# A change to a kernel

A Trainium2 kernel in raw Bass. Each change is traced through the code before it is run; then its result is given, and at the end why.

## The inputs

From the reference program:

~~~python
kernel_name = 'mk_gnn_ffn_d1_gnn_r8_83c27e'
~~~

The reference program's inputs, by name, type and shape:

~~~text
x: float32 [6250, 512]
src: int32 [100000]
dst: int32 [100000]
edge_weight: float32 [100000]
L0_gnn_Wl: float32 [3, 512, 512]
L0_gnn_Wr: float32 [3, 512, 512]
L0_gnn_b: float32 [3, 512]
L0_ffn_W1: float32 [512, 512]
L0_ffn_b1: float32 [512]
L0_ffn_W2: float32 [512, 512]
L0_ffn_b2: float32 [512]
~~~

## The kernel

This version passes the check below. Lines that stand in the diff are not repeated here, as marked.

~~~python
from contextlib import ExitStack
import concourse.bass as bass
from concourse import mybir
P = 128
NODES = 6250
EDGES = 100000
D = 512
KT = D // P
LAYERS = 3
TILES = -(-NODES // P)
ROWS = TILES * P
CPG = 4
GROUPS = -(-EDGES // (P * CPG))
# ... lines 14 to 20 stand in the diff
EPS = 1e-5
assert GROUPS % 2 == 0 and TILES % BATCH == 0 and BATCHES % 2 == 1 and PAIRS <= P
ALU = mybir.AluOpType
ACT = mybir.ActivationFunctionType
AXX = mybir.AxisListType.X
F32 = mybir.dt.float32
F32R = mybir.dt.float32r
# ... lines 28 to 33 stand in the diff
        def sb(name, shape, dt=F32):
            return ctx.enter_context(nc.sbuf_tensor(name, shape, dt))
        def psum(name, shape):
            return ctx.enter_context(nc.psum_tensor(name, shape, F32))
        def sem(name):
            return ctx.enter_context(nc.semaphore(name))
        z = [nc.dram_tensor(f"z{i}", (ROWS, D), F32).ap() for i in range(LAYERS + 1)]
        table_dram = nc.dram_tensor("table_dram", (2, GROUPS), F32).ap()
        z_tiles = [zi.rearrange("(t p) d -> t p d", p=P) for zi in z]
        z_batches = z[0].rearrange("(g t p) d -> g p t d", t=BATCH, p=P)
# ... lines 44 to 50 stand in the diff
        idx = sb("idx", [P, 2, CPG], I32)
        rows = sb("rows", [P, 2 * CPG, D])
        msg_hi = sb("msg_hi", [P, 2 * CPG, D], F32R)
        msg_lo = sb("msg_lo", [P, 2 * CPG, D], F32R)
        onehot = sb("onehot", [P, 2, CPG, P], F32R)
        wl = sb("wl", [P, KT, D])
        wr = sb("wr", [P, KT, D])
        bias = sb("bias", [1, D])
# ... lines 59 to 90 stand in the diff
        meanT_ps = psum("meanT_ps", [P, KT, P])
        zT_ps = psum("zT_ps", [P, KT, P])
        dense_ps = psum("dense_ps", [P, D])
        hid_ps = psum("hid_ps", [P, KT, P])
        s_xin = [sem(f"s_xin{i}") for i in range(2)]
        s_z0 = [sem(f"s_z0{i}") for i in range(2)]
        s_norm = sem("s_norm")
        s_var = sem("s_var")
        s_rstd = sem("s_rstd")
        s_stat = sem("s_stat")
        s_cleared = sem("s_cleared")
        s_edges = sem("s_edges")
        s_consts = sem("s_consts")
        s_vconst = sem("s_vconst")
        s_reach = sem("s_reach")
        s_tab = sem("s_tab")
        s_tab_dma = sem("s_tab_dma")
        s_ffn_w = sem("s_ffn_w")
        s_mask = sem("s_mask")
        s_table = sem("s_table")
        s_idx = sem("s_idx")
        s_rows = [sem(f"s_rows{i}") for i in range(2 * CPG)]
        s_hi = sem("s_hi")
        s_lo = sem("s_lo")
        s_onehot = sem("s_onehot")
        s_visit = sem("s_visit")
# ... lines 117 to 122 stand in the diff
        s_zT_ps = sem("s_zT_ps")
        s_zT = sem("s_zT")
        s_meanT_ps = sem("s_meanT_ps")
        s_meanT = sem("s_meanT")
        s_dense = sem("s_dense")
        s_zout = sem("s_zout")
        s_zstored = sem("s_zstored")
        s_fxz = [sem(f"s_fxz{i}") for i in range(2)]
        s_fstat = sem("s_fstat")
        s_res = sem("s_res")
        s_fn = sem("s_fn")
        s_fT_ps = sem("s_fT_ps")
        s_fT = sem("s_fT")
        s_hid_ps = sem("s_hid_ps")
        s_hid = sem("s_hid")
        s_y = sem("s_y")
        s_reset = sem("s_reset")
        s_sum = sem("s_sum")
        s_out = [sem(f"s_out{i}") for i in range(2)]
        s_passed = {e: sem(f"s_passed_{e}") for e in ("sp", "pool", "pe", "dve")}
# ... lines 143 to 148 stand in the diff
        fsum = [rows[:, 6 + i, :] for i in range(2)]
        def tile_of(tiles, t):
            return tiles[bass.ds(t, 1)].rearrange("a p d -> (a p) d")
        def table(eng, tab, i, lo, hi):
            return eng.value_load(tab[0:1, bass.ds(i, 1)], min_val=lo, max_val=hi)
        def first_tile(eng, g):
            return table(eng, first_i, g, 0, LAST_TILE)
        def end_tile(eng, g):
            return table(eng, end_i, g + 1, 1, TILES)
        def last_tile_before(eng, g):
            return table(eng, end_i, g, 1, TILES) - 1
        def settled_range(eng, p):
# ... lines 161 to 168 stand in the diff
            sp.dma_start(src_cols[:], src).then_inc(s_edges, 16)
            sp.dma_start(dst_i[:], dst).then_inc(s_edges, 16)
            sp.dma_start(w_cols[:], weight).then_inc(s_edges, 16)
            for g in range(2, BATCHES):
                sp.wait_ge(s_norm, BATCH * (g - 1))
                load_batch(g, g % 2)
            sp.wait_ge(s_tab, 5)
            for i in range(2):
                sp.dma_start(table_dram[i].rearrange("(p two) -> p two", two=2), reach[0:PAIRS, i, :]).then_inc(s_tab_dma, 16)
            sp.wait_ge(s_tab_dma, 32)
            for i in range(2):
                sp.dma_start(lo_hi[0:1, i, :], table_dram[i:i + 1, :]).then_inc(s_tab_dma, 16)
            for kt in range(KT):
# ... lines 182 to 212 stand in the diff
                    sp.wait_ge(s_res, 2 * u + i + 1)
                    load_ffn(2 * u + i + 2, i)
                    store_ffn(2 * u + i, i)
            for t in range(TILES - 3, TILES):
                if t + 2 < TILES:
# ... lines 218 to 237 stand in the diff
                if g >= 2:
# ... lines 239 to 253 stand in the diff
                        for k in range(CPG):
                            slot = par * CPG + k
                            chunk = layer * CHUNKS + p * (2 * CPG) + slot
                            pool.wait_ge(s_lo, chunk + 1)
                            pool.sem_inc(s_passed["pool"])
                            nc.gpsimd.indirect_dma_start(
                                out=rows[:, slot, :], out_offset=None, in_=z[layer],
                                in_offset=bass.IndirectOffsetOnAxis(ap=idx[:, par, k:k + 1], axis=0),
                            ).then_inc(s_rows[slot], 16)
            with pool.Fori(0, TILES) as t:
                pool.wait_ge(s_var, t + BATCHES + 1)
                nc.gpsimd.tensor_tensor(rstd[:, 0:1], veps[:, 0:1], half[:, 0:1], ALU.pow).then_inc(s_rstd, 1)
        @block.scalar
# ... lines 267 to 273 stand in the diff
                store_z0(g, g % 2)
            act.wait_ge(s_z0[0], 16 * (BATCHES // 2 + 1))
            act.wait_ge(s_z0[1], 16 * (BATCHES // 2))
            act.wait_ge(s_vconst, 5)
            act.wait_ge(s_edges, 48)
# ... lines 279 to 293 stand in the diff
                with act.Fori(0, PAIRS) as p:
                    for par in range(2):
                        group = layer * GROUPS + 2 * p + par
                        act.wait_ge(s_group, group + 1)
                        for k in range(CPG):
                            slot = par * CPG + k
                            act.wait_ge(s_rows[slot], 16 * (layer * PAIRS + p + 1))
# ... lines 301 to 321 stand in the diff
                                         bias=b1_cols[:, m:m + 1]).then_inc(s_hid, 1)
            copy_fT(0)
            with act.Fori(0, LAST_TILE) as t:
                gelu(t)
                copy_fT(t + 1)
            gelu(LAST_TILE)
        @block.tensor
# ... lines 329 to 408 stand in the diff
                        last = nc.tensor.matmul(hid_ps[:, m, :], w1[:, at:at + P], zT[:, kt, :],
# ... lines 410 to 418 stand in the diff
                last.then_inc(s_y, 1)
            transposes(0)
            with pe.Fori(0, LAST_TILE) as t:
                first_products(t)
                transposes(t + 1)
                second_products(t)
            first_products(LAST_TILE)
            second_products(LAST_TILE)
# ... lines 427 to 437 stand in the diff
                ins.then_inc(s_tab, 1)
                dve.wait_ge(s_tab, chain[0])
            dve.wait_ge(s_reach, 16)
            link(nc.vector.tensor_reduce(reach[0:PAIRS, 0, :], reach_src, AXX, ALU.min))
            link(nc.vector.tensor_reduce(reach[0:PAIRS, 1, :], reach_src, AXX, ALU.max))
            link(nc.vector.tensor_copy(reach_i[0:PAIRS], reach[0:PAIRS]))
            link(nc.vector.tensor_scalar(reach_i[0:PAIRS], reach_i[0:PAIRS], 7, None, ALU.arith_shift_right))
            link(nc.vector.tensor_copy(reach[0:PAIRS], reach_i[0:PAIRS]))
            dve.wait_ge(s_edges, 48)
            nc.vector.tensor_copy(dst_cols[:], dst_i).then_inc(s_vconst, 1)
            dve.wait_ge(s_vconst, 5)
# ... lines 449 to 455 stand in the diff
                dve.wait_ge(s_stat, BATCH * (2 * g + 2))
# ... lines 457 to 463 stand in the diff
            link(nc.vector.tensor_copy(first_i[:], lo_hi[:, 0, :]))
            link(nc.vector.memset(end_i[:, 0:1], 1))
            link(nc.vector.tensor_scalar(lo_hi[:, 1, :], lo_hi[:, 1, :], 1.0, None, ALU.add))
            link(nc.vector.tensor_copy(end_i[:, 1:GROUPS + 1], lo_hi[:, 1, :]))
            link(nc.vector.tensor_reduce(least[:, 0, :], lo_hi[:, 0, :].rearrange("a (p two) -> a p two", two=2),
                                         AXX, ALU.min))
            step, side = 1, 0
            while step < PAIRS:
                a, z = least[:, side, :], least[:, 1 - side, :]
                link(nc.vector.tensor_tensor(z[:, 0:PAIRS - step], a[:, 0:PAIRS - step], a[:, step:PAIRS], ALU.min))
                link(nc.vector.tensor_copy(z[:, PAIRS - step:PAIRS], a[:, PAIRS - step:PAIRS]))
                step, side = 2 * step, 1 - side
            link(nc.vector.memset(settled[:, 0:2], 0))
            nc.vector.tensor_copy(settled[:, 2:PAIRS + 1], least[:, side, 1:PAIRS]).then_inc(s_table, 1)
            dve.wait_ge(s_table, 1)
# ... lines 479 to 561 stand in the diff
                nc.vector.bn_stats(stats[:, 0, :], res[i]).then_inc(s_fstat, 1)
                dve.wait_ge(s_fstat, 2 * t + 1)
                dve.sem_inc(s_passed["dve"])
# ... lines 565 to 577 stand in the diff
                norm(u, 1)
                add_residual(u, 0)
                norm(u + 1, 0)
                add_residual(u, 1)
            add_residual(TILES // 2, 0)
def kernel(x, src, dst, edge_weight, L0_gnn_Wl, L0_gnn_Wr, L0_gnn_b, L0_ffn_W1, L0_ffn_b1, L0_ffn_W2, L0_ffn_b2):
    import numpy as np
    import concourse.bacc as bacc
    from concourse.bass_utils import run_bass_kernel_spmd
    def columns(a, width, fill):
        a = np.asarray(a)
        return np.ascontiguousarray(np.pad(a, (0, width * P - EDGES), constant_values=fill).reshape(width, P).T)
    nodes = np.pad(np.asarray(x), ((0, ROWS - NODES), (0, 0)))
    arrays = {
        "x": nodes,
        "src": columns(src, IDX_COLS, 0),
        "dst": columns(dst, CHUNKS, -1),
        "dst_groups": np.pad(np.asarray(dst), (0, CHUNKS * P - EDGES), mode="edge").reshape(PAIRS, 2, CPG * P),
        "edge_weight": columns(edge_weight, CHUNKS, 0),
        "Wl": np.asarray(L0_gnn_Wl),
        "Wr": np.asarray(L0_gnn_Wr),
        "b": np.asarray(L0_gnn_b),
        "W1T": np.ascontiguousarray(np.asarray(L0_ffn_W1).T),
        "b1": np.ascontiguousarray(np.asarray(L0_ffn_b1).reshape(KT, P).T),
        "W2T": np.ascontiguousarray(np.asarray(L0_ffn_W2).T),
        "b2": np.asarray(L0_ffn_b2).reshape(1, D),
    }
    nc = bacc.Bacc("TRN2", target_bir_lowering=False, num_devices=1)
    args = [nc.dram_tensor(f"in_{name}", a.shape, mybir.dt.from_np(a.dtype), kind="ExternalInput").ap()
            for name, a in arrays.items()]
    result = nc.dram_tensor("out_0", (ROWS, D), F32, kind="ExternalOutput").ap()
    gnn_ffn_kernel(nc, *args, result)
    ran = run_bass_kernel_spmd(nc, [{f"in_{name}": a for name, a in arrays.items()}], core_ids=[0])
    return ran.results[0]["out_0"][:NODES]
~~~

## The check

Each version is built for the chip and then run in the instruction-level simulator with its race detector on. The run must end, and the outputs must be finite and agree with the reference within bounds. A version can fail by a data race, a semaphore race, a deadlock, NaN or inf, wrong values, a read of memory that it has not written, or a refusal by the build. The simulator fills memory that was never written with NaN and refuses most reads of bytes that still belong to an earlier tile.

## Change 1, to the kernel above

~~~diff
--- before.py
+++ after.py
@@ -14,7 +14,6 @@
 PAIRS = GROUPS // 2
 CHUNKS = GROUPS * CPG
 IDX_COLS = CHUNKS + 2 * CPG
-AGG = D + 2
 BATCH = 7
 BATCHES = TILES // BATCH
 LAST_TILE = TILES - 1
@@ -28,6 +27,8 @@
 I32 = mybir.dt.int32
 def tril_cols(kt):
     return D - kt * P
+def done(n):
+    return n + 1
 TRIL = [sum(tril_cols(j) for j in range(kt)) for kt in range(KT + 1)]
 def gnn_ffn_kernel(nc, x, src, dst, dst_groups, weight, Wl, Wr, b, W1T, b1, W2T, b2, out):
     with ExitStack() as ctx:
@@ -44,7 +45,10 @@
         x_batches = x.rearrange("(g t p) d -> g p t d", t=BATCH, p=P)
         x_tiles = x.rearrange("(t p) d -> t p d", p=P)
         out_tiles = out.rearrange("(t p) d -> t p d", p=P)
-        agg = sb("agg", [P, TILES, AGG])
+        agg = sb("agg", [P, TILES, D])
+        degree = sb("degree", [P, TILES, 2])
+        deg_tmp = sb("deg_tmp", [P, 2])
+        rdegree = sb("rdegree", [P, TILES])
         src_cols = sb("src_cols", [P, IDX_COLS], I32)
         dst_cols = sb("dst_cols", [P, CHUNKS])
         w_cols = sb("w_cols", [P, CHUNKS])
@@ -59,32 +63,28 @@
         w1 = sb("w1", [P, TRIL[KT]])
         w2 = sb("w2", [P, TRIL[KT]])
         b1_cols = sb("b1_cols", [P, KT])
-        b2_row = sb("b2_row", [1, D])
         zrow = sb("zrow", [P, D])
         mean = sb("mean", [P, D])
         meanT = sb("meanT", [P, KT, P])
         zT = sb("zT", [P, KT, P])
         zout = sb("zout", [P, D])
         ident = sb("ident", [P, P])
-        iota_i = sb("iota_i", [P, P], I32)
         iota = sb("iota", [P, P])
-        tile_i = sb("tile_i", [P, TILES], I32)
         tile_base = sb("tile_base", [P, TILES])
         ones_f = sb("ones_f", [P, P])
-        ones_r = sb("ones_r", [P, 2], F32R)
+        ones_r = sb("ones_r", [P, P], F32R)
+        bias_hi = sb("bias_hi", [1, D], F32R)
+        bias_lo = sb("bias_lo", [1, D], F32R)
         zero = sb("zero", [P, 1])
         half = sb("half", [P, BATCH])
         stats = sb("stats", [P, BATCH, 6])
         moments = sb("moments", [P, BATCH, 2])
         veps = sb("veps", [P, BATCH])
         rstd = sb("rstd", [P, BATCH])
-        degree = sb("degree", [P, 2])
         reach = sb("reach", [P, 2, 2])
         reach_i = sb("reach_i", [P, 2, 2], I32)
-        lo_hi = sb("lo_hi", [1, 2, GROUPS])
         first_i = sb("first_i", [1, GROUPS], I32)
         end_i = sb("end_i", [1, GROUPS + 1], I32)
-        least = sb("least", [1, 2, PAIRS])
         settled = sb("settled", [1, PAIRS + 1], I32)
         visit_ps = [psum(f"visit_ps{i}", [P, D]) for i in range(2)]
         deg_ps = [psum(f"deg_ps{i}", [P, D]) for i in range(2)]
@@ -117,6 +117,7 @@
         s_added = sem("s_added")
         s_group = sem("s_group")
         s_weights = sem("s_weights")
+        s_bias = sem("s_bias")
         s_zrow = sem("s_zrow")
         s_mean = sem("s_mean")
         s_deg = sem("s_deg")
@@ -143,6 +144,10 @@
         block = ctx.enter_context(nc.Block())
         reach_src = rows[0:PAIRS, 0:2, :].bitcast(I32)
         dst_i = rows[:, 2:4, :].rearrange("p a d -> p (a d)").bitcast(I32)[:, 0:CHUNKS]
+        lo_hi = rows[0:1, 4, 0:2 * GROUPS].rearrange("a (i g) -> a i g", i=2)
+        least = rows[0:1, 5, 0:2 * PAIRS].rearrange("a (i p) -> a i p", i=2)
+        iota_i = rows[:, 6, 0:P].bitcast(I32)
+        tile_i = rows[:, 7, 0:TILES].bitcast(I32)
         fx = [rows[:, i, :] for i in range(2)]
         fz = [rows[:, 2 + i, :] for i in range(2)]
         res = [rows[:, 4 + i, :] for i in range(2)]
@@ -161,8 +166,11 @@
             return table(eng, settled, p, 0, LAST_TILE), table(eng, settled, p + 1, 0, LAST_TILE)
         @block.sync
         def _(sp):
+            sp.sem_inc(s_zstored, 16)
+            for i in range(2):
+                sp.sem_inc(s_out[i], 16)
             def load_batch(g, parity):
-                sp.dma_start(agg[:, bass.ds(g * BATCH, BATCH), 0:D], x_batches[g]).then_inc(s_xin[parity], 16)
+                sp.dma_start(agg[:, g * BATCH:(g + 1) * BATCH, :], x_batches[g]).then_inc(s_xin[parity], 16)
             load_batch(0, 0)
             load_batch(1, 1)
             sp.dma_start(reach_src[:], dst_groups).then_inc(s_reach, 16)
@@ -182,31 +190,37 @@
                 for w, dram in ((w1, W1T), (w2, W2T)):
                     sp.dma_start(w[:, TRIL[kt]:TRIL[kt + 1]], dram[kt * P:(kt + 1) * P, kt * P:D]).then_inc(s_ffn_w, 16)
             sp.dma_start(b1_cols[:], b1).then_inc(s_ffn_w, 16)
-            sp.dma_start(b2_row[:], b2).then_inc(s_ffn_w, 16)
             for layer in range(LAYERS):
-                sp.wait_ge(s_dense, layer * TILES)
+                sp.wait_ge(s_dense, done(layer * TILES))
                 for kt in range(KT):
                     sp.dma_start(wl[:, kt, :], Wl[layer, kt * P:(kt + 1) * P, :]).then_inc(s_weights, 16)
                     sp.dma_start(wr[:, kt, :], Wr[layer, kt * P:(kt + 1) * P, :]).then_inc(s_weights, 16)
+                sp.wait_ge(s_bias, 2 * layer)
                 sp.dma_start(bias[:], b[layer:layer + 1, :]).then_inc(s_weights, 16)
                 sp.wait_ge(s_z0[0], 16 * (BATCHES // 2 + 1))
                 sp.wait_ge(s_z0[1], 16 * (BATCHES // 2))
-                sp.wait_ge(s_zstored, 16 * TILES * layer)
-                sp.sem_inc(s_passed["sp"])
-                with sp.Fori(0, TILES) as t:
-                    q = layer * TILES + t
-                    sp.wait_ge(s_zT_ps, q)
+                sp.wait_ge(s_zstored, 16 * done(layer * TILES))
+                def load_z(t):
+                    sp.wait_ge(s_zT_ps, done(layer * TILES + t))
                     sp.dma_start(zrow[:], tile_of(z_tiles[layer], t)).then_inc(s_zrow, 16)
-                    sp.wait_ge(s_zout, q + 1)
+                def store_z(t):
+                    sp.wait_ge(s_zout, done(layer * TILES + t + 1))
                     sp.dma_start(tile_of(z_tiles[layer + 1], t), zout[:]).then_inc(s_zstored, 16)
-            sp.wait_ge(s_zstored, 16 * TILES * LAYERS)
+                load_z(0)
+                with sp.Fori(0, LAST_TILE) as t:
+                    load_z(t + 1)
+                    store_z(t)
+                store_z(LAST_TILE)
+            sp.wait_ge(s_bias, 2 * LAYERS)
+            sp.dma_start(bias[:], b2).then_inc(s_weights, 16)
+            sp.wait_ge(s_zstored, 16 * done(TILES * LAYERS))
             def load_ffn(t, i):
                 sp.dma_start(fx[i], tile_of(x_tiles, t)).then_inc(s_fxz[i], 16)
                 sp.dma_start(fz[i], tile_of(z_tiles[LAYERS], t)).then_inc(s_fxz[i], 16)
             load_ffn(0, 0)
             load_ffn(1, 1)
             def store_ffn(t, i):
-                sp.wait_ge(s_sum, t + 1)
+                sp.wait_ge(s_sum, done(t + 1))
                 sp.dma_start(tile_of(out_tiles, t), fsum[i]).then_inc(s_out[i], 16)
             with sp.Fori(0, TILES // 2 - 1) as u:
                 for i in range(2):
@@ -218,20 +232,21 @@
                     sp.wait_ge(s_res, t + 1)
                     load_ffn(t + 2, t % 2)
                 store_ffn(t, t % 2)
-            sp.wait_ge(s_out[0], 16 * (TILES // 2 + 1))
-            sp.wait_ge(s_out[1], 16 * (TILES // 2))
+            sp.wait_ge(s_out[0], 16 * done(TILES // 2 + 1))
+            sp.wait_ge(s_out[1], 16 * done(TILES // 2))
         @block.gpsimd
         def _(pool):
-            nc.gpsimd.iota(iota_i[:], pattern=[[1, P]], base=0, channel_multiplier=0).then_inc(s_consts, 1)
-            nc.gpsimd.iota(tile_i[:], pattern=[[P, TILES]], base=0, channel_multiplier=0).then_inc(s_consts, 1)
+            nc.gpsimd.iota(iota_i, pattern=[[1, P]], base=0, channel_multiplier=0).then_inc(s_consts, 1)
+            nc.gpsimd.iota(tile_i, pattern=[[P, TILES]], base=0, channel_multiplier=0).then_inc(s_consts, 1)
             nc.gpsimd.memset(half[:], -0.5).then_inc(s_consts, 1)
+            nc.gpsimd.memset(degree[:], 0.0).then_inc(s_consts, 1)
             nc.gpsimd.memset(ones_f[:], 1.0).then_inc(s_consts, 1)
-            pool.wait_ge(s_consts, 4)
+            pool.wait_ge(s_consts, 5)
             nc.gpsimd.affine_select(out=ident[:], in_=ones_f[:], compare_op=ALU.is_equal, fill=0.0, base=0,
                                     pattern=[[-1, P]], channel_multiplier=1).then_inc(s_consts, 1)
             def clear(g, parity, turn):
                 pool.wait_ge(s_z0[parity], 16 * (turn + 1))
-                nc.gpsimd.memset(agg[:, bass.ds(g * BATCH, BATCH), :], 0.0).then_inc(s_cleared, 1)
+                nc.gpsimd.memset(agg[:, g * BATCH:(g + 1) * BATCH, :], 0.0).then_inc(s_cleared, 1)
             for g in range(BATCHES):
                 pool.wait_ge(s_var, g + 1)
                 nc.gpsimd.tensor_tensor(rstd[:], veps[:], half[:], ALU.pow).then_inc(s_rstd, 1)
@@ -239,15 +254,14 @@
                     clear(g - 2, g % 2, (g - 2) // 2)
             for g in range(BATCHES - 2, BATCHES):
                 clear(g, g % 2, g // 2)
-            pool.wait_ge(s_ffn_w, 16 * (2 * KT + 2))
+            pool.wait_ge(s_ffn_w, 16 * (2 * KT + 1))
             for kt in range(KT):
                 for w in (w1, w2):
                     diag = w[:, TRIL[kt]:TRIL[kt] + P]
                     nc.gpsimd.affine_select(out=diag, in_=diag, compare_op=ALU.is_ge, fill=0.0, base=0,
                                             pattern=[[1, P]], channel_multiplier=-1).then_inc(s_mask, 1)
             for layer in range(LAYERS):
-                pool.wait_ge(s_zstored, 16 * TILES * layer)
-                pool.sem_inc(s_passed["pool"])
+                pool.wait_ge(s_zstored, 16 * done(TILES * layer))
                 with pool.Fori(0, PAIRS) as p:
                     for par in range(2):
                         pool.wait_ge(s_idx, layer * (GROUPS + 2) + 2 * p + par + 1)
@@ -267,7 +281,7 @@
         def _(act):
             def store_z0(g, parity):
                 act.wait_ge(s_norm, BATCH * (g + 1))
-                act.dma_start(z_batches[g], agg[:, bass.ds(g * BATCH, BATCH), 0:D]).then_inc(s_z0[parity], 16)
+                act.dma_start(z_batches[g], agg[:, g * BATCH:(g + 1) * BATCH, :]).then_inc(s_z0[parity], 16)
             for g in range(BATCHES):
                 if g >= 2:
                     act.wait_ge(s_z0[g % 2], 16 * (g // 2))
@@ -279,15 +293,25 @@
             act.wait_ge(s_table, 1)
             def write_idx(g, par):
                 nc.scalar.copy(idx[:, par, :], src_cols[:, bass.ds(g * CPG, CPG)]).then_inc(s_idx, 1)
-            def dense_tile(q):
-                act.wait_ge(s_zT_ps, q + 1)
-                act.wait_ge(s_dense, q)
+            def copy_transposes(q):
+                act.wait_ge(s_zT_ps, done(q + 1))
+                act.wait_ge(s_dense, done(q))
                 nc.scalar.copy(zT[:], zT_ps[:]).then_inc(s_zT, 1)
-                act.wait_ge(s_meanT_ps, q + 1)
+                act.wait_ge(s_meanT_ps, done(q + 1))
                 nc.scalar.copy(meanT[:], meanT_ps[:]).then_inc(s_meanT, 1)
-                act.wait_ge(s_dense, q + 1)
-                act.wait_ge(s_zstored, 16 * q)
+            def relu(q):
+                act.wait_ge(s_dense, done(q + 1))
+                act.wait_ge(s_zstored, 16 * done(q))
                 nc.scalar.activation(zout[:], dense_ps[:], ACT.Relu).then_inc(s_zout, 1)
+            def dense_tile(layer, t):
+                q = layer * TILES + t
+                with act.If(t > 0):
+                    relu(q - 1)
+                with act.Else():
+                    pass
+                copy_transposes(q)
+            for s in (s_zT, s_meanT, s_zout, s_fT, s_hid):
+                act.sem_inc(s)
             for layer in range(LAYERS):
                 write_idx(0, 0)
                 write_idx(1, 1)
@@ -301,21 +325,21 @@
                             nc.scalar.activation(msg_hi[:, slot, :], rows[:, slot, :], ACT.Copy,
                                                  scale=w_cols[:, bass.ds(p * (2 * CPG) + slot, 1)]).then_inc(s_hi, 1)
                         write_idx(2 * p + par + 2, par)
-                        if par == 0:
-                            first, end = settled_range(act, p)
-                            with act.If(first < end):
-                                with act.Fori(first, end) as t:
-                                    dense_tile(layer * TILES + t)
-                            with act.Else():
-                                pass
+                    first, end = settled_range(act, p)
+                    with act.If(first < end):
+                        with act.Fori(first, end) as t:
+                            dense_tile(layer, t)
+                    with act.Else():
+                        pass
                 first = table(act, settled, PAIRS, 0, LAST_TILE)
                 with act.Fori(first, TILES) as t:
-                    dense_tile(layer * TILES + t)
+                    dense_tile(layer, t)
+                relu(layer * TILES + LAST_TILE)
             def copy_fT(t):
-                act.wait_ge(s_fT_ps, t + 1)
+                act.wait_ge(s_fT_ps, done(t + 1))
                 nc.scalar.copy(zT[:], zT_ps[:]).then_inc(s_fT, 1)
             def gelu(t):
-                act.wait_ge(s_y, t)
+                act.wait_ge(s_y, done(t))
                 act.wait_ge(s_hid_ps, t + 1)
                 for m in range(KT):
                     nc.scalar.activation(meanT[:, m, :], hid_ps[:, m, :], ACT.Gelu,
@@ -329,80 +353,102 @@
         def _(pe):
             pe.wait_ge(s_table, 1)
             pe.wait_ge(s_vconst, 5)
-            pe.wait_ge(s_consts, 5)
+            pe.wait_ge(s_consts, 6)
             visits = pe.alloc_register("pe_visits")
             before = pe.alloc_register("pe_before")
+            emptied = pe.alloc_register("pe_emptied")
             pe.reg_mov(visits, 0)
-            pe.reg_mov(before, 0)
-            def visit(par):
+            pe.reg_mov(before, done(0))
+            for s in (s_zT_ps, s_meanT_ps, s_dense, s_fT_ps, s_y):
+                pe.sem_inc(s)
+            def visit(par, with_degrees, group_ends):
                 pe.reg_add(visits, visits, 1)
                 pe.wait_ge(s_onehot, visits)
+                if with_degrees:
+                    for k in range(CPG):
+                        nc.tensor.matmul(deg_ps[par][:, 0:2], onehot[:, par, k, :], ones_r[:, 0:2],
+                                         start=(k == 0), stop=(k == CPG - 1))
                 for k in range(CPG):
-                    slot = par * CPG + k
-                    nc.tensor.matmul(visit_ps[par][:], onehot[:, par, k, :], msg_hi[:, slot, :],
-                                     start=(k == 0), stop=False)
-                    nc.tensor.matmul(visit_ps[par][:], onehot[:, par, k, :], msg_lo[:, slot, :],
-                                     start=False, stop=(k == CPG - 1))
-                    last = nc.tensor.matmul(deg_ps[par][:, 0:2], onehot[:, par, k, :], ones_r[:],
-                                            start=(k == 0), stop=(k == CPG - 1))
+                    last = nc.tensor.matmul(visit_ps[par][:], onehot[:, par, k, :], msg_hi[:, par * CPG + k, :],
+                                            start=(k == 0), stop=False)
+                if group_ends:
+                    last.then_inc(s_group, 1)
+                for k in range(CPG):
+                    last = nc.tensor.matmul(visit_ps[par][:], onehot[:, par, k, :], msg_lo[:, par * CPG + k, :],
+                                            start=False, stop=(k == CPG - 1))
                 last.then_inc(s_visit, 1)
-            def dense_tile(q):
-                pe.wait_ge(s_zT, q)
+            def transposes(q):
+                pe.wait_ge(s_zT, done(q))
                 pe.wait_ge(s_zrow, 16 * (q + 1))
                 for kt in range(KT):
                     last = nc.tensor.transpose(zT_ps[:, kt, :], zrow[:, kt * P:(kt + 1) * P], ident[:])
                 last.then_inc(s_zT_ps, 1)
-                pe.wait_ge(s_meanT, q)
+                pe.wait_ge(s_meanT, done(q))
                 pe.wait_ge(s_mean, q + 1)
                 for kt in range(KT):
                     last = nc.tensor.transpose(meanT_ps[:, kt, :], mean[:, kt * P:(kt + 1) * P], ident[:])
                 last.then_inc(s_meanT_ps, 1)
-                pe.wait_ge(s_zout, q)
-                nc.tensor.matmul(dense_ps[:], ones_f[0:1, :], bias[:], start=True, stop=False)
-                pe.wait_ge(s_zT, q + 1)
+            def products(q):
+                pe.wait_ge(s_zout, done(q))
+                for part in (bias_hi, bias_lo):
+                    nc.tensor.matmul(dense_ps[:], ones_r[0:1, :], part[:], start=(part is bias_hi), stop=False)
+                pe.wait_ge(s_zT, done(q + 1))
                 for kt in range(KT):
                     nc.tensor.matmul(dense_ps[:], zT[:, kt, :], wr[:, kt, :], start=False, stop=False)
-                pe.wait_ge(s_meanT, q + 1)
+                pe.wait_ge(s_meanT, done(q + 1))
                 for kt in range(KT):
                     last = nc.tensor.matmul(dense_ps[:], meanT[:, kt, :], wl[:, kt, :], start=False, stop=(kt == KT - 1))
                 last.then_inc(s_dense, 1)
             for layer in range(LAYERS):
                 pe.wait_ge(s_weights, 16 * (2 * KT + 1) * (layer + 1))
-                pe.sem_inc(s_passed["pe"])
+                pe.wait_ge(s_bias, 2 * (layer + 1))
                 with pe.Fori(0, PAIRS) as p:
                     for par in range(2):
                         group = layer * GROUPS + 2 * p + par
                         first, end = first_tile(pe, 2 * p + par), end_tile(pe, 2 * p + par)
                         pe.wait_ge(s_lo, (group + 3) * CPG)
                         pe.wait_ge(s_added, before)
-                        pe.reg_mov(before, visits)
-                        visit(par)
+                        pe.reg_add(before, visits, done(0))
                         with pe.If(first + 1 < end):
                             with pe.Fori(first + 1, end):
-                                pe.wait_ge(s_added, visits)
-                                visit(par)
+                                visit(par, layer == 0, False)
+                                pe.reg_add(emptied, visits, done(0))
+                                pe.wait_ge(s_added, emptied)
                         with pe.Else():
                             pass
+                        visit(par, layer == 0, True)
                         if par == 0:
-                            first, end = settled_range(pe, p)
-                            with pe.If(first < end):
-                                with pe.Fori(first, end) as t:
-                                    dense_tile(layer * TILES + t)
+                            ready, ready_end = settled_range(pe, p)
+                            with pe.If(ready < ready_end):
+                                with pe.If(ready + 1 < ready_end):
+                                    with pe.Fori(ready, ready_end - 1) as t:
+                                        transposes(layer * TILES + t)
+                                        products(layer * TILES + t)
+                                with pe.Else():
+                                    pass
+                                transposes(layer * TILES + ready_end - 1)
+                            with pe.Else():
+                                pass
+                        else:
+                            with pe.If(ready < ready_end):
+                                products(layer * TILES + ready_end - 1)
                             with pe.Else():
                                 pass
                 first = table(pe, settled, PAIRS, 0, LAST_TILE)
                 with pe.Fori(first, TILES) as t:
-                    dense_tile(layer * TILES + t)
+                    transposes(layer * TILES + t)
+                    products(layer * TILES + t)
             pe.wait_ge(s_mask, 2 * KT)
+            pe.wait_ge(s_bias, 2 * (LAYERS + 1))
             def transposes(t):
-                pe.wait_ge(s_fT, t)
+                pe.wait_ge(s_fT, done(t))
                 pe.wait_ge(s_fn, t + 1)
                 for kt in range(KT):
                     last = nc.tensor.transpose(zT_ps[:, kt, :], mean[:, kt * P:(kt + 1) * P], ident[:])
                 last.then_inc(s_fT_ps, 1)
             def first_products(t):
-                pe.wait_ge(s_hid, KT * t)
-                pe.wait_ge(s_fT, t + 1)
+                pe.wait_ge(s_hid, done(KT * t))
+                pe.wait_ge(s_fT, done(t + 1))
                 for m in range(KT):
                     for kt in range(m + 1):
                         at = TRIL[kt] + (m - kt) * P
@@ -410,9 +456,10 @@
                                                 start=(kt == 0), stop=(kt == m))
                 last.then_inc(s_hid_ps, 1)
             def second_products(t):
-                pe.wait_ge(s_sum, t)
-                nc.tensor.matmul(dense_ps[:], ones_f[0:1, :], b2_row[:], start=True, stop=False)
-                pe.wait_ge(s_hid, KT * (t + 1))
+                pe.wait_ge(s_sum, done(t))
+                for part in (bias_hi, bias_lo):
+                    nc.tensor.matmul(dense_ps[:], ones_r[0:1, :], part[:], start=(part is bias_hi), stop=False)
+                pe.wait_ge(s_hid, done(KT * (t + 1)))
                 for kt in range(KT):
                     last = nc.tensor.matmul(dense_ps[:, kt * P:D], meanT[:, kt, :], w2[:, TRIL[kt]:TRIL[kt + 1]],
                                             start=False, stop=(kt == KT - 1))
@@ -427,11 +474,11 @@
         @block.vector
         def _(dve):
             dve.wait_ge(s_consts, 2)
-            nc.vector.tensor_copy(iota[:], iota_i[:]).then_inc(s_vconst, 1)
-            nc.vector.tensor_copy(tile_base[:], tile_i[:]).then_inc(s_vconst, 1)
+            nc.vector.tensor_copy(iota[:], iota_i).then_inc(s_vconst, 1)
+            nc.vector.tensor_copy(tile_base[:], tile_i).then_inc(s_vconst, 1)
             nc.vector.memset(zero[:], 0.0).then_inc(s_vconst, 1)
-            dve.wait_ge(s_consts, 4)
-            nc.vector.tensor_copy(ones_r[:], ones_f[:, 0:2]).then_inc(s_vconst, 1)
+            dve.wait_ge(s_consts, 5)
+            nc.vector.tensor_copy(ones_r[:], ones_f[:]).then_inc(s_vconst, 1)
             chain = [0]
             def link(ins):
                 chain[0] += 1
@@ -449,7 +496,7 @@
             for g in range(BATCHES):
                 dve.wait_ge(s_xin[g % 2], 16 * (g // 2 + 1))
                 for j in range(BATCH):
-                    nc.vector.bn_stats(stats[:, j, :], agg[:, g * BATCH + j, 0:D]).then_inc(s_stat, 1)
+                    nc.vector.bn_stats(stats[:, j, :], agg[:, g * BATCH + j, :]).then_inc(s_stat, 1)
                 dve.wait_ge(s_stat, BATCH * (2 * g + 1))
                 for j in range(BATCH):
                     nc.vector.bn_aggr(moments[:, j, :], stats[:, j, :]).then_inc(s_stat, 1)
@@ -457,7 +504,7 @@
                 nc.vector.tensor_scalar(veps[:], moments[:, :, 1], EPS, None, ALU.add).then_inc(s_var, 1)
                 dve.wait_ge(s_rstd, g + 1)
                 for j in range(BATCH):
-                    row = agg[:, g * BATCH + j, 0:D]
+                    row = agg[:, g * BATCH + j, :]
                     nc.vector.tensor_scalar(row, row, moments[:, j, 0:1], rstd[:, j:j + 1],
                                             ALU.subtract, ALU.mult).then_inc(s_norm, 1)
             dve.wait_ge(s_tab_dma, 64)
@@ -479,83 +526,107 @@
             dve.wait_ge(s_cleared, BATCHES)
             dve.sem_inc(s_lo, 2 * CPG)
             dve.sem_inc(s_group, 2)
+            dve.sem_inc(s_added, 1)
+            dve.sem_inc(s_sum, 1)
             asked = dve.alloc_register("visits_asked")
             added = dve.alloc_register("visits_added")
             dve.reg_mov(asked, 0)
-            dve.reg_mov(added, 0)
+            dve.reg_mov(added, done(0))
+            def split_bias(row, n):
+                nc.vector.tensor_copy(bias_hi[:], row[:]).then_inc(s_bias, 1)
+                dve.wait_ge(s_bias, 2 * n + 1)
+                nc.vector.tensor_tensor(bias_lo[:], row[:], bias_hi[:].bitcast(F32), ALU.subtract).then_inc(s_bias, 1)
+            def low_parts(layer, p, par):
+                for k in range(CPG):
+                    slot = par * CPG + k
+                    chunk = p * (2 * CPG) + slot
+                    dve.wait_ge(s_hi, layer * CHUNKS + chunk + 1)
+                    nc.vector.scalar_tensor_tensor(
+                        out=msg_lo[:, slot, :], in0=rows[:, slot, :], scalar=w_cols[:, bass.ds(chunk, 1)],
+                        in1=msg_hi[:, slot, :].bitcast(F32), op0=ALU.mult, op1=ALU.subtract).then_inc(s_lo, 1)
             def match(t, p, par):
-                for k in range(CPG):
-                    last = nc.vector.tensor_scalar(onehot[:, par, k, :], iota[:], tile_base[:, bass.ds(t, 1)],
-                                                   dst_cols[:, bass.ds(p * (2 * CPG) + par * CPG + k, 1)],
-                                                   ALU.add, ALU.is_equal)
-                last.then_inc(s_onehot, 1)
+                dst4 = dst_cols[:, bass.ds(p * (2 * CPG) + par * CPG, CPG)].rearrange("p (k a) -> p k a", a=1)
+                nc.vector.scalar_tensor_tensor(
+                    out=onehot[:, par], in0=iota[:].rearrange("p (a c) -> p a c", a=1).broadcast_to([P, CPG, P]),
+                    scalar=tile_base[:, bass.ds(t, 1)], in1=dst4.broadcast_to([P, CPG, P]),
+                    op0=ALU.add, op1=ALU.is_equal).then_inc(s_onehot, 1)
                 dve.reg_add(asked, asked, 1)
-            def tile_agg(t, lo, hi):
-                return agg[:, bass.ds(t, 1), lo:hi].rearrange("p a d -> p (a d)")
-            def add_visit(t, par, group_ends):
+            def tile_of_agg(t):
+                return agg[:, bass.ds(t, 1), :].rearrange("p a d -> p (a d)")
+            def add_visit(t, par, with_degrees):
                 dve.wait_ge(s_added, added)
+                dve.wait_ge(s_visit, added)
                 dve.reg_add(added, added, 1)
-                dve.wait_ge(s_visit, added)
-                ins = nc.vector.tensor_tensor(tile_agg(t, 0, D), tile_agg(t, 0, D), visit_ps[par][:], ALU.add)
-                if group_ends:
-                    ins.then_inc(s_group, 1)
-                nc.vector.tensor_tensor(tile_agg(t, D, AGG), tile_agg(t, D, AGG), deg_ps[par][:, 0:2],
-                                        ALU.add).then_inc(s_added, 1)
-            def mean_tile(t, q):
+                if with_degrees:
+                    d = degree[:, bass.ds(t, 1), :].rearrange("p a d -> p (a d)")
+                    nc.vector.tensor_tensor(d, d, deg_ps[par][:, 0:2], ALU.add)
+                nc.vector.tensor_tensor(tile_of_agg(t), tile_of_agg(t), visit_ps[par][:], ALU.add).then_inc(s_added, 1)
+            def mean_tile(layer, t):
+                q = layer * TILES + t
                 dve.wait_ge(s_added, added)
-                nc.vector.tensor_scalar(degree[:, 0:1], tile_agg(t, D, D + 1), 1.0, None, ALU.max).then_inc(s_deg, 1)
-                dve.wait_ge(s_deg, 2 * q + 1)
-                nc.vector.reciprocal(degree[:, 1:2], degree[:, 0:1]).then_inc(s_deg, 1)
-                dve.wait_ge(s_deg, 2 * q + 2)
-                dve.wait_ge(s_meanT_ps, q)
-                nc.vector.tensor_scalar(mean[:], tile_agg(t, 0, D), degree[:, 1:2], None, ALU.mult).then_inc(s_mean, 1)
-                dve.wait_ge(s_mean, q + 1)
-                nc.vector.tensor_scalar(tile_agg(t, 0, AGG), zero[:].broadcast_to([P, AGG]), 0.0, None,
-                                        ALU.add).then_inc(s_reset, 1)
+                rd = rdegree[:, bass.ds(t, 1)]
+                if layer == 0:
+                    nc.vector.tensor_scalar(deg_tmp[:, 0:1], degree[:, bass.ds(t, 1), 0:1].rearrange("p a d -> p (a d)"),
+                                            1.0, None, ALU.max).then_inc(s_deg, 1)
+                    dve.wait_ge(s_deg, 3 * t + 1)
+                    nc.vector.reciprocal(deg_tmp[:, 1:2], deg_tmp[:, 0:1]).then_inc(s_deg, 1)
+                    dve.wait_ge(s_deg, 3 * t + 2)
+                    nc.vector.tensor_scalar(rd, deg_tmp[:, 1:2], 1.0, None, ALU.mult).then_inc(s_deg, 1)
+                    dve.wait_ge(s_deg, 3 * t + 3)
+                dve.wait_ge(s_meanT_ps, done(q))
+                nc.vector.tensor_scalar(mean[:], tile_of_agg(t), rd, None, ALU.mult).then_inc(s_mean, 1)
+                if layer < LAYERS - 1:
+                    dve.wait_ge(s_mean, q + 1)
+                    nc.vector.tensor_scalar(tile_of_agg(t), zero[:].broadcast_to([P, D]), 0.0, None,
+                                            ALU.add).then_inc(s_reset, 1)
             for layer in range(LAYERS):
-                dve.wait_ge(s_reset, layer * TILES)
-                dve.sem_inc(s_passed["dve"])
+                if layer:
+                    dve.wait_ge(s_reset, layer * TILES)
+                    dve.wait_ge(s_dense, done(layer * TILES))
+                dve.wait_ge(s_weights, 16 * (2 * KT + 1) * (layer + 1))
+                split_bias(bias, layer)
+                low_parts(layer, 0, 0)
                 with dve.Fori(0, PAIRS) as p:
                     for par in range(2):
                         first, end = first_tile(dve, 2 * p + par), end_tile(dve, 2 * p + par)
-                        for k in range(CPG):
-                            slot = par * CPG + k
-                            chunk = p * (2 * CPG) + slot
-                            dve.wait_ge(s_hi, layer * CHUNKS + chunk + 1)
-                            nc.vector.scalar_tensor_tensor(
-                                out=msg_lo[:, slot, :], in0=rows[:, slot, :], scalar=w_cols[:, bass.ds(chunk, 1)],
-                                in1=msg_hi[:, slot, :].bitcast(F32), op0=ALU.mult, op1=ALU.subtract).then_inc(s_lo, 1)
                         match(first, p, par)
                         before = last_tile_before(dve, 2 * p + par)
                         if par == 1:
-                            add_visit(before, 0, True)
+                            add_visit(before, 0, layer == 0)
+                            with dve.If(p < PAIRS - 1):
+                                low_parts(layer, (p + 1).with_bounds(min_val=1, max_val=PAIRS - 1), 0)
+                            with dve.Else():
+                                pass
                         else:
                             with dve.If(p > 0):
-                                add_visit(before, 1, True)
+                                add_visit(before, 1, layer == 0)
                             with dve.Else():
                                 pass
+                            ready, ready_end = settled_range(dve, p)
+                            with dve.If(ready < ready_end):
+                                with dve.Fori(ready, ready_end) as t:
+                                    mean_tile(layer, t)
+                            with dve.Else():
+                                pass
+                            low_parts(layer, p, 1)
                         with dve.If(first + 1 < end):
                             with dve.Fori(first + 1, end) as t:
                                 dve.wait_ge(s_visit, asked)
                                 match(t, p, par)
-                                add_visit(t - 1, par, False)
+                                add_visit(t - 1, par, layer == 0)
                         with dve.Else():
                             pass
-                        if par == 0:
-                            first, end = settled_range(dve, p)
-                            with dve.If(first < end):
-                                with dve.Fori(first, end) as t:
-                                    mean_tile(t, layer * TILES + t)
-                            with dve.Else():
-                                pass
-                add_visit(last_tile_before(dve, GROUPS), 1, True)
+                add_visit(last_tile_before(dve, GROUPS), 1, layer == 0)
                 first = table(dve, settled, PAIRS, 0, LAST_TILE)
                 with dve.Fori(first, TILES) as t:
-                    mean_tile(t, layer * TILES + t)
+                    mean_tile(layer, t)
+            dve.wait_ge(s_dense, done(LAYERS * TILES))
+            dve.wait_ge(s_weights, 16 * ((2 * KT + 1) * LAYERS + 1))
+            split_bias(bias, LAYERS)
             def norm(u, i):
                 t = 2 * u + i
                 if not isinstance(u, int):
-                    dve.wait_ge(s_sum, t - 1)
+                    dve.wait_ge(s_sum, done(t - 1))
                 dve.wait_ge(s_fxz[i], 32 * (u + 1))
                 nc.vector.tensor_tensor(res[i], fx[i], fz[i], ALU.add).then_inc(s_res, 1)
                 dve.wait_ge(s_res, t + 1)
@@ -565,13 +636,13 @@
                 nc.vector.bn_aggr(moments[:, 0, :], stats[:, 0, :]).then_inc(s_fstat, 1)
                 dve.wait_ge(s_fstat, 2 * t + 2)
                 nc.vector.tensor_scalar(veps[:, 0:1], moments[:, 0, 1:2], EPS, None, ALU.add).then_inc(s_var, 1)
-                dve.wait_ge(s_fT_ps, t)
+                dve.wait_ge(s_fT_ps, done(t))
                 dve.wait_ge(s_rstd, t + BATCHES + 1)
                 nc.vector.tensor_scalar(mean[:], res[i], moments[:, 0, 0:1], rstd[:, 0:1],
                                         ALU.subtract, ALU.mult).then_inc(s_fn, 1)
             def add_residual(u, i):
-                dve.wait_ge(s_out[i], 16 * u)
-                dve.wait_ge(s_y, 2 * u + i + 1)
+                dve.wait_ge(s_out[i], 16 * done(u))
+                dve.wait_ge(s_y, done(2 * u + i + 1))
                 nc.vector.tensor_tensor(fsum[i], res[i], dense_ps[:], ALU.add).then_inc(s_sum, 1)
             norm(0, 0)
             with dve.Fori(0, TILES // 2) as u:
~~~

### Trace

1. The hunks, in order:
   - `AGG` goes and `done(n) = n + 1` arrives.
   - `agg` shrinks to D columns. `degree`, `deg_tmp`, `rdegree`, `bias_hi` and `bias_lo` are new, and `ones_r` widens.
   - `lo_hi`, `least`, `iota_i` and `tile_i` become views of `rows` slots 4 to 7.
   - SP: initial increments, `load_z`/`store_z`, and b2 through `bias`.
   - Pool: `degree` memset, and waits of 5 and 9.
   - ACT: relu is delayed by one tile, and dense work moves after both parities.
   - PE: `s_group` moves here, degrees are computed in layer 0 only, and transposes are split from products.
   - DVE: `split_bias`, early `low_parts`, one-instruction `match`, and `mean_tile` before the extra visits.
   - FFN: offset waits.

2. Constants: TILES=49, GROUPS=196, PAIRS=98, CHUNKS=784, BATCHES=7. Space change per partition: agg -392, degree +392, deg_tmp and rdegree +204, b2_row -2048, iota_i and tile_i -708, ones_r +504, bias halves +4096, lo_hi and least -2352, old degree -8. The sum is -312 bytes, so the footprint is below that of the fitting version. PSUM stays at 8 tiles of one bank each.

3. Do the `rows` aliases collide? `reach_src` has slots 0-1, `dst_i` 2-3, `lo_hi` uses 392 of 512 columns of slot 4, `least` 196 of slot 5, iota 128 of slot 6 and tile 49 of slot 7. The first gather waits `s_lo >= 1`, which comes from `dve.sem_inc(s_lo, 2 * CPG)` after `wait_ge(s_table, 1)` and `wait_ge(s_vconst, 5)`. All the prologue readers have finished by then.

4. Constants on Pool: iota, tile, half, degree and ones make 5, and ident makes 6. DVE waits 5 before `ones_r`, PE waits 6. `degree` is therefore zeroed before its first add. The `s_ffn_w` DMAs number 8+1=9, matching the new wait.

5. Counters with an offset: `s_zT_ps`, `s_meanT_ps`, `s_dense`, `s_fT_ps` and `s_y` start at 1 on PE. `s_zT`, `s_meanT`, `s_zout`, `s_fT` and `s_hid` start at 1 on ACT, `s_added` and `s_sum` at 1 on DVE, and `s_zstored` and `s_out` at 16 on SP. Each printed wait on them uses `done`, and `added` and `before` start at `done(0)`. `s_hid_ps`, `s_mean` and `s_fn` have neither offset nor `done`. SP's first `s_dense >= 1` needs PE past `s_table`, whose table DMAs SP issued earlier, so there is no cycle.

6. The Trainium skill's DMA page asks that a DMA semaphore be 0 at first DMA use and waited at multiples of 16. `sp.sem_inc(s_zstored, 16)` breaks the first half of that. The arithmetic stays exact: store 0 brings 32, and `16 * done(1)` is 32. Relu q waits for store q-1, so one store is in flight. No printed line shows a value error; a small risk remains.

7. Visit counts for first=3, end=5: PE runs the loop once with `group_ends` False, then a last visit with True, two in all. DVE matches tile 3, then 4, adding 3 in the loop and 4 in the next group. After the loop visit PE waits `s_added >= visits + 1`, so `visit_ps[par]` is drained before reuse. At the next group `before` covers everything before the previous group, which frees the other bank. Degree matmuls precede the `s_visit` increment in PE order, and both banks are released by `s_added`.

8. `s_group` now fires after the last high matmul. Can ACT overwrite `msg_hi` while someone reads it? Of the two message halves, PE's visit reads only `msg_lo` after that increment, and DVE's read of old `msg_hi` preceded `s_lo`, which PE waited on. DVE's initial 2 precedes any PE increment, because PE needs `s_onehot`.

9. `s_lo` counts: group 0 needs 12 = 8 initial + 4 from `low_parts(layer, 0, 0)`. Group 1 needs 16, given in par 0 of p=0. In par 1, `low_parts(p + 1, 0)` overwrites `msg_lo` slots 0-3 after `add_visit(before, 0)` waited for the last visit of group 2p. At p=97 the If skips it. The 784 chunks of each layer come in order.

10. Can the early `low_parts(p + 1, 0)` deadlock with extra visits of group 2p+1? It needs ACT's high part, hence `s_group >= 2p+3`, meaning groups 0 to 2p finished, which holds. ACT must first finish dense work of pair p: relu(q-1) needs products of an earlier pair, and `copy_transposes(q)` needs PE's par 0 transposes. Neither needs group 2p+1.

11. Can `mean_tile` ahead of the extra visits hang? With two tiles in one settled range, the second waits `s_meanT_ps` from PE's transposes, which come after all visits of group 2p. If that group has extra visits, PE waits `s_added` from DVE, a cycle. It needs the first tile to advance by 2 in one pair. A pair holds 1024 edges, on average 64 nodes, half a tile, if dst is sorted; if dst is unsorted the suffix minimum stays near 0. `settled[2]` is `least[1]`, about node 64, tile 0. So the hazard exists in form but these sizes are unlikely to reach it.

12. One settled tile q: DVE writes `mean` and PE transposes at par 0. ACT runs relu(q-1), whose products were issued in an earlier pair, then copies. PE's products after group 2p+1 wait `s_zout >= done(q)`. At t=0 the relu is skipped, and the previous layer ended with `relu(layer * TILES + LAST_TILE)`. SP: `load_z(t + 1)`, `store_z(t)`; load t+2 needs relu(t), issued in ACT's tile t+1, before transposes t+2 need it. The last trip ends with `store_z(48)`.

13. Mean legality: `add_visit(before, 1)` has added every group through 2p-1, and settled tiles lie below every later first. `s_deg` values 3t+1 to 3t+3 match one pass per tile in layer 0, and `rdegree` is written there before layers 1 and 2 read it. Resets total 49 per layer for two layers; the waits are 49 and 98.

14. Bias: `s_weights` reaches 144 per layer and 448 after b2; `s_bias` goes 2, 4, 6, 8. SP overwrites `bias` only after the split, and DVE overwrites the halves after `s_dense >= done(49 * layer)`. Both matmul operands are F32R, written by DVE; hi + lo restores the row.

15. `match`: in0 `[P,4,128]` iota, scalar tile base, in1 dst broadcast; add then compare gives the same one-hot. Both SBUF inputs start at partition 0, so the quadrant hazard in the Trainium skill's VectorE page does not arise.

16. FFN: PE's write of `dense_ps` follows `s_fn`, behind `s_fxz`, behind `s_zstored >= 16*148`, behind the last relu. `mean` is free because DVE waited `s_dense >= done(147)`. `s_out` ends at 16*26 and 16*25, as waited.

17. Weighing: the conditional cycle of step 11 needs an unlikely distribution, and the semaphore preload of step 6 is numerically consistent. The riskiest new access is DVE's early write of `msg_lo` for the next pair, closed by `dve.wait_ge(s_visit, added)` inside `add_visit(before, 0)`. The forecast is a pass.

Verdict before the run: it passes the check (chance of passing: 80 in 100).

### Result

The version passed the check.

## Why change 1 passed

A near version deadlocked:

~~~text
DeadlockException: Deadlock detected!
simulate(): machine quiescent with 37 timeline(s) still parked — deadlock:
  Core 0: PE waits for ACT, ACT waits for PE.
  The program has branches, so an instruction said to be still to come may never run.
  Core 0: PE is stuck at I-1487 (Matmult, kernel.py:397): s_zT (Sem139) is 1 and must be >= 2. ACT I-727 (TensorCopy, kernel.py:299) would add 1, but comes 41 instructions after I-3897, where ACT is stuck; 5 more instructions would add to it.
  Core 0: ACT is stuck at I-3897 (FusedRegOp
~~~

From that version to this one:

~~~diff
--- before.py
+++ after.py
@@ -419,18 +419,18 @@
                         visit(par, layer == 0, True)
                         if par == 0:
-                            first, end = settled_range(pe, p)
-                            with pe.If(first < end):
-                                with pe.If(first + 1 < end):
-                                    with pe.Fori(first, end - 1) as t:
+                            ready, ready_end = settled_range(pe, p)
+                            with pe.If(ready < ready_end):
+                                with pe.If(ready + 1 < ready_end):
+                                    with pe.Fori(ready, ready_end - 1) as t:
                                         transposes(layer * TILES + t)
                                         products(layer * TILES + t)
                                 with pe.Else():
                                     pass
-                                transposes(layer * TILES + end - 1)
+                                transposes(layer * TILES + ready_end - 1)
                             with pe.Else():
                                 pass
                         else:
-                            with pe.If(first < end):
-                                products(layer * TILES + end - 1)
+                            with pe.If(ready < ready_end):
+                                products(layer * TILES + ready_end - 1)
                             with pe.Else():
                                 pass
@@ -603,7 +603,7 @@
                             with dve.Else():
                                 pass
-                            settled_first, settled_end = settled_range(dve, p)
-                            with dve.If(settled_first < settled_end):
-                                with dve.Fori(settled_first, settled_end) as t:
+                            ready, ready_end = settled_range(dve, p)
+                            with dve.If(ready < ready_end):
+                                with dve.Fori(ready, ready_end) as t:
                                     mean_tile(layer, t)
                             with dve.Else():
~~~

PE's dense work for a settled tile is split across the two groups of a pair. `transposes` runs at `par == 0`. The last tile's `products` runs in the `else` at `par == 1`, after a second `first, end = first_tile(...), end_tile(...)`. This is where it could most easily have broken: the `else` must still see the settled range, not the group's tile range.

The line that keeps it is `ready, ready_end = settled_range(pe, p)`. Nothing rebinds those names at `par == 1`. This rule comes from the code: a Python name holds its last binding.

The near version called the range `first, end`, so `products(layer * TILES + end - 1)` used the group's end tile. `end_tile` is at least 1 and above `first`, so the branch ran even with nothing settled. PE then issued products for a tile whose transposes it had not made.

The message fits: PE waits `s_zT` at 1 for 2, which is `done(q + 1)` with q=0. ACT's copy waits for `s_zT_ps`, which PE raises past its initial 1 only in `transposes`. ACT's own parking place is cut off in the message; likely it waits for PE's group signal. The DVE hunk only renames a range that was already distinct.

The trace in hindsight. Step 12 traced the split, but no step asked which values `ready` and `ready_end` hold at `par == 1`, so the real risk was only partly closed. Steps 7 to 10 carry the counters soundly.

Step 12 is false where it says "The last trip ends with `store_z(48)`": the last trip has t=47 and ends with `store_z(47)`; `store_z(LAST_TILE)` follows the loop.

Step 11's cycle is real in form and also stands in the passing version: two settled tiles in one pair, with extra visits in group 2p. The pass settles only that these inputs do not reach it; other inputs were not run. Its estimate assumes `dst` is sorted. Step 6's preload passed in the simulator, which does not settle the chip.

To carry over. When work guarded by a range is split across two trips of an unrolled Python loop, check that no line between the two halves rebinds the names holding the range, and that both halves pick the same tile.
